# A change to a kernel

A Trainium2 kernel in Tile for eight cores. Each change is traced through the code before it is run; then its result is given, and at the end why.

## The reference

~~~python
import numpy as np
import jax
import jax.numpy as jnp
def _softmax(x, axis=-1):
    return jax.nn.softmax(x, axis=axis)
def _gelu(x):
    return jax.nn.gelu(x, approximate=True)
def _silu(x):
    return jax.nn.silu(x)
def _sigmoid(x):
    return jax.nn.sigmoid(x)
def _layernorm(x, axis=-1, eps=1e-05):
    m = jnp.mean(x, axis=axis, keepdims=True)
    v = jnp.var(x, axis=axis, keepdims=True)
    return (x - m) / jnp.sqrt(v + eps)
def _scatter_add(tgt, idx, src, axis=0):
    return tgt.at[idx].add(src)
def _segment_sum(src, seg, n):
    return jax.ops.segment_sum(src, seg, n)
kernel_name = 'mk_adj_ffn_d1_adj_r2_e3c1ee'
def setup_float32(seed: int=0):
    np.random.seed(seed)
    _w = jnp.asarray
    def _rec_inputs():
        import jax
        import jax.numpy as jnp
        _gk = jax.random.key(0)
        x = -0.0002928 + 1 * jax.random.normal(jax.random.fold_in(_gk, 1), (16, 512, 128), jnp.float32)
        _w = (1.0 + jnp.arange(512, dtype=jnp.float32)) ** (-0.5)
        _w = _w / _w.mean()
        _pij = jnp.clip(0.00390625 * _w[:, None] * _w[None, :], 0.0, 1.0)
        _a = jax.random.uniform(jax.random.fold_in(_gk, 2), (16, 512, 512)) < _pij
        _af = _a.astype(jnp.float32)
        _af = _af * jax.random.uniform(jax.random.fold_in(_gk, 3), (16, 512, 512), jnp.float32, 0.05, 0.999995)
        adj = _af
        return (x, adj)
    x, adj = _rec_inputs()
    def _L0_gnn_setup():
        import jax, jax.numpy as jnp
        import numpy as np
        B, N, D = (4, 2048, 128)
        DENSITY = 0.02
        key = jax.random.key(0)
        kx, ka1, ka2, kwt, kbt, kwh, kth = jax.random.split(key, 7)
        x = jax.random.normal(kx, (B, N, D), dtype=jnp.float32)
        mask = jax.random.uniform(ka1, (B, N, N)) < DENSITY
        vals = jax.random.uniform(ka2, (B, N, N), dtype=jnp.float32)
        adj = jnp.where(mask, vals, 0.0).astype(jnp.float32)
        s = 0.02
        W_t = s * jax.random.normal(kwt, (D, D), dtype=jnp.float32)
        b_t = s * jax.random.normal(kbt, (D,), dtype=jnp.float32)
        W_h = s * jax.random.normal(kwh, (D, D), dtype=jnp.float32)
        theta = s * jax.random.normal(kth, (D, D), dtype=jnp.float32)
        return {'x': x, 'adj': adj, 'W_t': W_t, 'b_t': b_t, 'W_h': W_h, 'theta': theta}
    _L0_gnn_all = _L0_gnn_setup()
    _L0_gnn_in = {k: v for k, v in _L0_gnn_all.items() if k in ('W_t', 'b_t', 'W_h', 'theta')}
    del _L0_gnn_all
    def _L0_ffn_setup():
        import jax, jax.numpy as jnp
        import numpy as np
        B, S, D, F, E, K = (8, 1024, 128, 512, 8, 2)
        key = jax.random.key(0)
        ks = jax.random.split(key, 10)
        s = 0.02
        return {'x': jax.random.normal(ks[0], (B, S, D), dtype=jnp.float32), 'Wr': jax.random.normal(ks[1], (D, E), dtype=jnp.float32) * s, 'W1s': jax.random.normal(ks[2], (D, F), dtype=jnp.float32) * s, 'b1s': jnp.zeros((F,), dtype=jnp.float32), 'W2s': jax.random.normal(ks[3], (F, D), dtype=jnp.float32) * s, 'b2s': jnp.zeros((D,), dtype=jnp.float32), 'W1p': jax.random.normal(ks[4], (E, D, F), dtype=jnp.float32) * s, 'b1p': jnp.zeros((E, F), dtype=jnp.float32), 'W2p': jax.random.normal(ks[5], (E, F, D), dtype=jnp.float32) * s, 'b2p': jnp.zeros((E, D), dtype=jnp.float32)}
    _L0_ffn_all = _L0_ffn_setup()
    _L0_ffn_in = {k: v for k, v in _L0_ffn_all.items() if k in ('Wr', 'W1s', 'b1s', 'W2s', 'b2s', 'W1p', 'b1p', 'W2p', 'b2p')}
    del _L0_ffn_all
    return {'x': x, 'adj': adj, 'L0_gnn_W_t': _L0_gnn_in['W_t'], 'L0_gnn_b_t': _L0_gnn_in['b_t'], 'L0_gnn_W_h': _L0_gnn_in['W_h'], 'L0_gnn_theta': _L0_gnn_in['theta'], 'L0_ffn_Wr': _L0_ffn_in['Wr'], 'L0_ffn_W1s': _L0_ffn_in['W1s'], 'L0_ffn_b1s': _L0_ffn_in['b1s'], 'L0_ffn_W2s': _L0_ffn_in['W2s'], 'L0_ffn_b2s': _L0_ffn_in['b2s'], 'L0_ffn_W1p': _L0_ffn_in['W1p'], 'L0_ffn_b1p': _L0_ffn_in['b1p'], 'L0_ffn_W2p': _L0_ffn_in['W2p'], 'L0_ffn_b2p': _L0_ffn_in['b2p']}
def reference_float32(x, adj, L0_gnn_W_t, L0_gnn_b_t, L0_gnn_W_h, L0_gnn_theta, L0_ffn_Wr, L0_ffn_W1s, L0_ffn_b1s, L0_ffn_W2s, L0_ffn_b2s, L0_ffn_W1p, L0_ffn_b1p, L0_ffn_W2p, L0_ffn_b2p):
    import jax
    import jax.numpy as jnp
    def _L0_gnn_ref(x, adj, W_t, b_t, W_h, theta):
        import jax, jax.numpy as jnp
        import numpy as np
        B, N, D = (4, 2048, 128)
        DENSITY = 0.02
        in_degrees = jnp.sum(adj, axis=-1)
        norm = jnp.power(in_degrees + 1e-06, -0.5)[..., None]
        f_hom = jnp.einsum('bnd,de->bne', x, theta) * norm
        f_hom = jnp.einsum('bnm,bmd->bnd', adj, f_hom) * norm
        f_het = jnp.einsum('bnd,de->bne', x, W_h)
        gate = jax.nn.sigmoid(jnp.einsum('bnd,de->bne', x, W_t) + b_t)
        out = gate * f_hom + (1.0 - gate) * f_het
        return jax.nn.elu(out)
    def _L0_ffn_ref(x, Wr, W1s, b1s, W2s, b2s, W1p, b1p, W2p, b2p):
        import jax, jax.numpy as jnp
        import numpy as np
        B, S, D, F, E, K = (8, 1024, 128, 512, 8, 2)
        gelu = lambda t: jax.nn.gelu(t, approximate=False)
        shared = gelu(x @ W1s + b1s) @ W2s + b2s
        rw = jax.nn.softmax(x @ Wr, axis=-1)
        topw, topi = jax.lax.top_k(rw, K)
        topw = topw / jnp.sum(topw, axis=-1, keepdims=True)
        mask = jnp.sum(jax.nn.one_hot(topi, E, dtype=topw.dtype) * topw[..., None], axis=-2)
        h = gelu(jnp.einsum('bsd,edf->bsef', x, W1p) + b1p)
        priv = jnp.einsum('bsef,efd->bsed', h, W2p) + b2p
        routed = jnp.einsum('bsed,bse->bsd', priv, mask)
        return shared + routed
    x = x + _L0_gnn_ref(_layernorm(x, axis=-1), adj, L0_gnn_W_t, L0_gnn_b_t, L0_gnn_W_h, L0_gnn_theta)
    x = x + _L0_ffn_ref(_layernorm(x, axis=-1), L0_ffn_Wr, L0_ffn_W1s, L0_ffn_b1s, L0_ffn_W2s, L0_ffn_b2s, L0_ffn_W1p, L0_ffn_b1p, L0_ffn_W2p, L0_ffn_b2p)
    return x
_drawn_inputs = setup_float32
def setup_float32(seed=0):
    import zlib
    import numpy as np
    out = dict(_drawn_inputs(seed))
    spreads = {'L0_ffn_b1s': (0.0, 0.8),
     'L0_ffn_b2s': (0.0, 0.8),
     'L0_ffn_b1p': (0.0, 0.8),
     'L0_ffn_b2p': (0.0, 2.0)}
    factors = {'L0_gnn_b_t': 5.716,
     'L0_gnn_W_h': 8.0,
     'L0_ffn_Wr': 8.0,
     'L0_ffn_W1s': 8.0,
     'L0_ffn_W2s': 8.0,
     'L0_ffn_W1p': 8.0,
     'L0_ffn_W2p': 8.0}
    for name, (base, spread) in spreads.items():
        noise = np.random.default_rng([zlib.crc32(name.encode()), seed]).standard_normal(out[name].shape)
        drawn = base * np.exp(spread * noise) if base else spread * noise
        out[name] = jnp.asarray(drawn.astype(out[name].dtype))
    for name, factor in factors.items():
        out[name] = (out[name] * factor).astype(out[name].dtype)
    return out
def setup_inputs():
    return {k: jnp.asarray(v).astype(jnp.bfloat16) for k, v in setup_float32(0).items()}
def reference(**inputs):
    out = reference_float32(**{k: v.astype(jnp.float32) for k, v in inputs.items()})
    return jax.tree.map(lambda v: v.astype(jnp.bfloat16), out)
~~~

## The kernel

This version passes the check below.

~~~python
from contextlib import ExitStack
import concourse.bass as bass
import concourse.tile as tile
from concourse import mybir
from concourse.masks import make_identity, make_upper_triangular
F32 = mybir.dt.float32
BF = mybir.dt.bfloat16
ACTF = mybir.ActivationFunctionType
OP = mybir.AluOpType
PE = mybir.EngineType.PE
C = 104
def input_shard_spec():
    ax = ("core_a", "core_b", "hbm")
    return {"x": (ax, None, None), "adj": (ax, None, None)}
def kernel(tc, ins, outs):
    nc = tc.nc
    out = outs[0]
    with ExitStack() as es:
        cst = es.enter_context(tc.tile_pool(name="cst", bufs=1))
        wrk = es.enter_context(tc.tile_pool(name="wrk", bufs=2))
        hp = es.enter_context(tc.tile_pool(name="hp", bufs=2))
        ps1 = es.enter_context(tc.psum_pool(name="ps1", bufs=4))
        ps2 = es.enter_context(tc.psum_pool(name="ps2", bufs=2))
        ones = cst.tile([128, 512], BF, name="ones")
        nc.vector.memset(ones[:], 1.0)
        ident = cst.tile([128, 128], BF, name="ident")
        make_identity(nc, ident[:])
        neghalf = cst.tile([128, 4], F32, name="neghalf")
        nc.vector.memset(neghalf[:], -0.5)
        eps = cst.tile([128, 2], F32, name="eps")
        nc.vector.memset(eps[:, 0:1], 1e-5)
        nc.vector.memset(eps[:, 1:2], 1e-6)
        upper = cst.tile([128, 128], BF, name="upper")
        make_upper_triangular(nc, upper[:], 1.0, diag=False)
        iota_i = cst.tile([128, C, 4], mybir.dt.int32, name="iota_i")
        nc.gpsimd.iota(iota_i[:], pattern=[[1, C], [0, 4]], base=0, channel_multiplier=0)
        iota = cst.tile([128, C, 4], BF, name="iota")
        nc.vector.tensor_copy(iota[:], iota_i[:])
        x_sb = cst.tile([128, 8, 128], BF, name="x_sb")
        adj_sb = cst.tile([128, 8, 512], BF, name="adj_sb")
        wg = cst.tile([128, 3, 128], BF, name="wg")
        bt = cst.tile([1, 128], BF, name="bt")
        wr = cst.tile([128, 8], BF, name="wr")
        wrl = cst.tile([128, 8], BF, name="wrl")
        wr2 = cst.tile([128, 16], BF, name="wr2")
        nc.gpsimd.memset(wr2[:], 0.0)
        b2 = cst.tile([128, 128], BF, name="b2")
        nc.gpsimd.memset(b2[:], 0.0)
        w1 = cst.tile([128, 9, 512], BF, name="w1")
        w1l = cst.tile([128, 9, 512], BF, name="w1l")
        w2 = cst.tile([128, 9, 4, 128], BF, name="w2")
        def load_x(b, eng):
            eng.dma_start(out=x_sb[:, b * 4:b * 4 + 4, :], in_=ins["x"][b].rearrange("(p i) d -> p i d", i=4))
        def load_adj(b, eng):
            eng.dma_start(out=adj_sb[:, b * 4:b * 4 + 4, :], in_=ins["adj"][b].rearrange("(p i) m -> p i m", i=4))
        load_x(0, nc.sync)
        load_x(1, nc.sync)
        load_adj(0, nc.sync)
        nc.scalar.dma_start(out=wg[:, 2, :], in_=ins["L0_gnn_theta"][:, :])
        load_adj(1, nc.sync)
        nc.scalar.dma_start(out=wg[:, 0, :], in_=ins["L0_gnn_W_t"][:, :])
        nc.scalar.dma_start(out=wg[:, 1, :], in_=ins["L0_gnn_W_h"][:, :])
        nc.scalar.dma_start(out=bt[:], in_=ins["L0_gnn_b_t"][:].rearrange("(o d) -> o d", o=1))
        nc.sync.dma_start(out=wr[:], in_=ins["L0_ffn_Wr"][:, :])
        nc.sync.dma_start(out=wrl[0:127, :], in_=ins["L0_ffn_Wr"][127:128, :].to_broadcast([127, 8]))
        nc.sync.dma_start(out=w1[0:127, 8, :], in_=ins["L0_ffn_W1s"][0:127, :])
        nc.sync.dma_start(out=w1l[0:127, 8, :], in_=ins["L0_ffn_W1s"][127:128, :].to_broadcast([127, 512]))
        nc.sync.dma_start(out=w1[127:128, 8, :], in_=ins["L0_ffn_b1s"][:].rearrange("(o f) -> o f", o=1))
        nc.sync.dma_start(out=w1[127:128, 0:8, :], in_=ins["L0_ffn_b1p"][:, :].rearrange("e (o f) -> o e f", o=1))
        for lo, hi in ((0, 2), (2, 8)):
            nc.sync.dma_start(out=w1[0:127, lo:hi, :], in_=ins["L0_ffn_W1p"][lo:hi, 0:127, :].rearrange("e d f -> d e f"))
            nc.sync.dma_start(out=w1l[0:127, lo:hi, :], in_=ins["L0_ffn_W1p"][lo:hi, 127:128, :].rearrange("e d f -> d e f").to_broadcast([127, hi - lo, 512]))
        nc.sync.dma_start(out=b2[8:16, :], in_=ins["L0_ffn_b2p"][:, :])
        nc.sync.dma_start(out=b2[16:17, :], in_=ins["L0_ffn_b2s"][:].rearrange("(o d) -> o d", o=1))
        nc.sync.dma_start(out=w2[:, 8, :, :], in_=ins["L0_ffn_W2s"][:, :].rearrange("(t p) d -> p t d", p=128))
        for lo, hi in ((0, 2), (2, 5), (5, 8)):
            nc.sync.dma_start(out=w2[:, lo:hi, :, :].rearrange("p e t d -> p (e t) d"), in_=ins["L0_ffn_W2p"][lo:hi].rearrange("e (t p) d -> p (e t) d", p=128))
        adjT = cst.tile([128, 2, 4, 512], BF, name="adjT")
        xn = cst.tile([128, 8, 128], BF, name="xn")
        xnT = cst.tile([128, 8, 128], BF, name="xnT")
        xn2 = cst.tile([128, 8, 128], BF, name="xn2")
        xn2T = cst.tile([128, 8, 128], BF, name="xn2T")
        x1 = cst.tile([128, 8, 128], F32, name="x1")
        nc.vector.memset(xn2[:, :, 127:128], 1.0)
        pmw = cst.tile([128, 8, 20], BF, name="pmw")
        nc.vector.memset(pmw[:], 1.0)
        maskT = cst.tile([128, 8, 128], BF, name="maskT")
        nc.gpsimd.memset(maskT[:], 0.0)
        iota_pi = cst.tile([128, 1], mybir.dt.int32, name="iota_pi")
        nc.gpsimd.iota(iota_pi[:], pattern=[[0, 1]], base=0, channel_multiplier=1)
        iota_p = cst.tile([128, 1], F32, name="iota_p")
        nc.vector.tensor_copy(iota_p[:], iota_pi[:])
        span_i = cst.tile([1, 2, 8, 8], mybir.dt.int32, name="span_i")
        nc.gpsimd.iota(span_i[:, 0], pattern=[[0, 8], [1, 8]], base=1, channel_multiplier=0)
        nc.gpsimd.iota(span_i[:, 1], pattern=[[0, 8], [-1, 8]], base=8, channel_multiplier=0)
        span = cst.tile([1, 2, 64], F32, name="span")
        nc.gpsimd.tensor_copy(span[:], span_i[:].rearrange("o k t e -> o k (t e)"))
        pmd = nc.dram_tensor("pmd", [4, 16, 256], BF)
        warm = ps2.tile([128, 512], F32, name="warm", tag="q")
        for _ in range(9):
            nc.tensor.matmul(warm[:], lhsT=ones[:, 0:128], rhs=ones[:], start=True, stop=True)
        rsd = cst.tile([128, 8], F32, name="rsd")
        nrm = cst.tile([128, 8], F32, name="nrm")
        hnrm = cst.tile([128, 8], F32, name="hnrm")
        st = cst.tile([128, 8, 6], F32, name="st")
        mv = cst.tile([128, 8, 2], F32, name="mv")
        vd = cst.tile([128, 8, 2], F32, name="vd")
        deg = cst.tile([128, 8], F32, name="deg")
        xm1 = cst.tile([128, 8, 128], F32, name="xm1")
        z = cst.tile([128, 8, 128], BF, name="z")
        tg = cst.tile([128, 8, 128], F32, name="tg")
        a2 = cst.tile([128, 8, 128], F32, name="a2")
        gh = cst.tile([128, 8, 128], F32, name="gh")
        oo = cst.tile([128, 8, 128], F32, name="oo")
        nm2 = cst.tile([128, 8], F32, name="nm2")
        junk = cst.tile([128, 1], F32, name="junk")
        rl = cst.tile([128, 8, 128], F32, name="rl")
        tp = cst.tile([128, 4, 128], F32, name="tp")
        ee = cst.tile([128, 8, 128], F32, name="ee")
        ppx = cst.tile([128, 8, 128], F32, name="ppx")
        st2 = cst.tile([128, 8, 6], F32, name="st2")
        mv2 = cst.tile([128, 8, 2], F32, name="mv2")
        ve2 = cst.tile([128, 8], F32, name="ve2")
        rs2 = cst.tile([128, 8], F32, name="rs2")
        V, S, G, T = nc.vector, nc.scalar, nc.gpsimd, nc.tensor
        hold = {}
        def stats(b):
            for t in range(b * 4, b * 4 + 4):
                V.bn_stats(out=st[:, t, :], in_=x_sb[:, t, :])
            for t in range(b * 4, b * 4 + 4):
                V.bn_aggr(out=mv[:, t, :], in_=st[:, t, :])
        def degrees(b):
            pd = ps1.tile([128, 4], F32, name="pd", tag="p")
            for i in range(4):
                for mt in range(4):
                    T.matmul(pd[:, i:i + 1], lhsT=adjT[:, b, mt, i * 128:(i + 1) * 128], rhs=ones[:, 0:1], start=(mt == 0), stop=(mt == 3))
            hold["pd", b] = pd
        def apply_v(t):
            V.tensor_scalar(out=xn[:, t, :], in0=x_sb[:, t, :], scalar1=mv[:, t, 0:1], scalar2=rsd[:, t:t + 1], op0=OP.subtract, op1=OP.mult)
        def apply_g(t):
            G.tensor_scalar(out=xn[:, t, :], in0=x_sb[:, t, :], scalar1=mv[:, t, 0:1], scalar2=rsd[:, t:t + 1], op0=OP.subtract, op1=OP.mult)
        def less1(b):
            for t in range(b * 4, b * 4 + 4):
                G.tensor_scalar(out=xm1[:, t, :], in0=x_sb[:, t, :], scalar1=1.0, scalar2=-1.0, op0=OP.mult, op1=OP.add)
        def adj_t(b, mt):
            pa = ps1.tile([128, 4, 128], BF, name="pa", tag="p")
            for i in range(4):
                T.transpose(pa[:, i, :], adj_sb[:, b * 4 + i, mt::4], ident[:])
            hold["pa", b, mt] = pa
        def adj_t1(mts):
            if "pa1" not in hold:
                pa1 = ps2.tile([128, 4, 4, 128], BF, name="pa1", tag="q")
                hold["pa1"] = pa1
            for mt in mts:
                for i in range(4):
                    T.transpose(hold["pa1"][:, mt, i, :], adj_sb[:, 4 + i, mt::4], ident[:])
        def adj_c1(lo, hi):
            S.copy(adjT[:, 1, lo:hi, :], hold["pa1"][:, lo:hi].rearrange("p m i n -> p m (i n)"))
        def adj_c(b, mt, eng):
            src = hold["pa", b, mt][:].rearrange("p i n -> p (i n)")
            if eng is S:
                S.copy(adjT[:, b, mt, :], src)
            else:
                V.tensor_copy(adjT[:, b, mt, :], src)
        def trans(src, dst, t0, nt, eng):
            pt = ps1.tile([128, nt, 128], BF, name="pt", tag="p")
            for i in range(nt):
                T.transpose(pt[:, i, :], src[:, t0 + i, :], ident[:])
            if eng is S:
                S.copy(dst[:, t0:t0 + nt, :], pt[:])
            else:
                V.tensor_copy(dst[:, t0:t0 + nt, :], pt[:])
        def hom(b):
            pz = ps1.tile([128, 4, 128], F32, name="pz", tag="p")
            for i in range(4):
                T.matmul(pz[:, i, :], lhsT=xnT[:, b * 4 + i, :], rhs=wg[:, 2, :], start=True, stop=True)
            hold["pz", b] = pz
        def zscale(b, eng):
            t0 = b * 4
            if eng is V:
                V.tensor_tensor(out=z[:, t0:t0 + 4, :], in0=hold["pz", b][:], in1=nrm[:, t0:t0 + 4].unsqueeze(2).to_broadcast([128, 4, 128]), op=OP.mult)
            else:
                for i in range(4):
                    S.mul(z[:, t0 + i, :], hold["pz", b][:, i, :], nrm[:, t0 + i:t0 + i + 1])
        def gates(b):
            pth = ps2.tile([128, 4, 256], F32, name="pth", tag="q")
            for i in range(4):
                T.matmul(pth[:, i, :], lhsT=xnT[:, b * 4 + i, :], rhs=wg[:, 0:2, :].rearrange("p k d -> p (k d)"), start=True, stop=False)
                T.matmul(pth[:, i, 0:128], lhsT=ones[0:1, 0:128], rhs=bt[:], start=False, stop=True)
            hold["pth", b] = pth
        def tanh_g(b):
            S.activation(tg[:, b * 4:b * 4 + 4, :], hold["pth", b][:, :, 0:128], ACTF.Tanh, scale=0.5)
        def het(b):
            V.scalar_tensor_tensor(out=a2[:, b * 4:b * 4 + 4, :], in0=tg[:, b * 4:b * 4 + 4, :], scalar=1.0, in1=hold["pth", b][:, :, 128:256], op0=OP.subtract, op1=OP.mult)
        def het_g(b):
            s = slice(b * 4, b * 4 + 4)
            S.copy(hs[:], hold["pth", b][:, :, 128:256])
            G.tensor_tensor(out=a2[:, s, :], in0=tg[:, s, :], in1=hs[:], op=OP.mult)
            G.tensor_tensor(out=a2[:, s, :], in0=a2[:, s, :], in1=hs[:], op=OP.subtract)
        def heat(n):
            if "heat" not in hold:
                hold["heat"] = ps2.tile([128, 512], F32, name="heat", tag="q")
            for _ in range(n):
                T.matmul(hold["heat"][:], lhsT=ones[:, 0:128], rhs=ones[:], start=True, stop=True)
        def agg(b, h):
            ph = ps1.tile([128, 2, 128], F32, name="ph", tag="p")
            for i in range(2):
                n0 = (h * 2 + i) * 128
                for mt in range(4):
                    T.matmul(ph[:, i, :], lhsT=adjT[:, b, mt, n0:n0 + 128], rhs=z[:, b * 4 + mt, :], start=(mt == 0), stop=(mt == 3))
            hold["ph", b, h] = ph
        def half(b, h):
            return slice(b * 4 + h * 2, b * 4 + h * 2 + 2)
        def gain(t):
            G.tensor_scalar(out=tp[:, t - 4, :], in0=tg[:, t, :], scalar1=1.0, scalar2=hnrm[:, t:t + 1], op0=OP.add, op1=OP.mult)
        def mix(b, h):
            s = half(b, h)
            if b:
                V.tensor_tensor(out=gh[:, s, :], in0=tp[:, h * 2:h * 2 + 2, :], in1=hold["ph", b, h][:], op=OP.mult)
                return
            V.scalar_tensor_tensor(out=gh[:, s, :], in0=tg[:, s, :], scalar=1.0, in1=hold["ph", b, h][:], op0=OP.add, op1=OP.mult)
        def osum(b, h):
            s = half(b, h)
            if b:
                G.tensor_tensor(out=oo[:, s, :], in0=gh[:, s, :], in1=a2[:, s, :], op=OP.add)
                return
            for t in range(s.start, s.stop):
                V.scalar_tensor_tensor(out=oo[:, t, :], in0=gh[:, t, :], scalar=hnrm[:, t:t + 1], in1=a2[:, t, :], op0=OP.mult, op1=OP.add)
        def neg(b, h):
            s = half(b, h)
            if b == 0:
                V.tensor_scalar(out=gh[:, s, :], in0=oo[:, s, :], scalar1=0.0, scalar2=-1.0, op0=OP.min, op1=OP.mult)
            else:
                S.activation(gh[:, s, :], oo[:, s, :], ACTF.Relu, scale=-1.0)
        def expo(b, h):
            s = half(b, h)
            S.activation(ee[:, s, :], gh[:, s, :], ACTF.Exp, scale=-1.0)
        def relux(b, h):
            s = half(b, h)
            S.activation(rl[:, s, :], oo[:, s, :], ACTF.Relu)
            G.tensor_tensor(out=ppx[:, s, :], in0=rl[:, s, :], in1=xm1[:, s, :], op=OP.add)
        def resid(b, h):
            s = half(b, h)
            V.tensor_tensor(out=x1[:, s, :], in0=ee[:, s, :], in1=ppx[:, s, :], op=OP.add)
        def stats2(b, h):
            s = half(b, h)
            for t in range(s.start, s.stop):
                V.bn_stats(out=st2[:, t, :], in_=x1[:, t, :])
            for t in range(s.start, s.stop):
                V.bn_aggr(out=mv2[:, t, :], in_=st2[:, t, :])
            V.tensor_scalar(out=ve2[:, s], in0=mv2[:, s, 1], scalar1=1e-5, scalar2=None, op0=OP.add)
            G.tensor_tensor(out=rs2[:, s], in0=ve2[:, s], in1=neghalf[:, 0:2], op=OP.pow)
        def apply2(b, h):
            t = half(b, h).start
            V.scalar_tensor_tensor(out=nm2[:, t:t + 1], in0=mv2[:, t, 0:1], scalar=-1.0, in1=rs2[:, t:t + 1], op0=OP.mult, op1=OP.mult)
            V.tensor_scalar(out=xn2[:, t + 1, 0:127], in0=x1[:, t + 1, 0:127], scalar1=mv2[:, t + 1, 0:1], scalar2=rs2[:, t + 1:t + 2], op0=OP.subtract, op1=OP.mult)
            S.activation(xn2[:, t, 0:127], x1[:, t, 0:127], ACTF.Identity, bias=nm2[:, t:t + 1], scale=rs2[:, t:t + 1])
        def trans2(b, h):
            trans(xn2, xn2T, b * 4 + h * 2, 2, V)
        def wsub(e):
            V.tensor_tensor(out=w1[0:127, e, :], in0=w1[0:127, e, :], in1=w1l[0:127, e, :], op=OP.subtract)
        wrf = cst.tile([128, 8], F32, name="wrf")
        def wsub_g(e):
            G.tensor_tensor(out=w1[0:127, e, :], in0=w1[0:127, e, :], in1=w1l[0:127, e, :], op=OP.subtract)
        def wrsub():
            G.tensor_tensor(out=wrf[0:127, :], in0=wr[0:127, :], in1=wrl[0:127, :], op=OP.subtract)
            G.tensor_copy(wr2[0:127, 0:8], wrf[0:127, :])
            G.tensor_tensor(out=wr2[0:127, 8:16], in0=wrf[0:127, :], in1=wr2[0:127, 0:8], op=OP.subtract)
        lgs = cst.tile([128, 8, 8], F32, name="lgs")
        selb = cst.tile([128, 8, 8], BF, name="selb")
        ovf = cst.tile([128, 8, 8], BF, name="ovf")
        st_ = [cst.tile([128, 16 * C + 96], BF, name=f"slot{k}") for k in range(2)]
        hhs = [cst.tile([128, 8 * C + 24], BF, name=f"hh{k}") for k in range(4)]
        for k in range(2):
            nc.gpsimd.memset(st_[k][:, 16 * C:], 0.0)
        for k in range(4):
            nc.gpsimd.memset(hhs[k][:, 8 * C:], 0.0)
        xgs = [cst.tile([128, 8, C], BF, name=f"xg{k}") for k in range(2)]
        pts = [cst.tile([128, 8, 256], BF, name=f"pts{k}") for k in range(2)]
        pmb = [cst.tile([128, 16, 256], BF, name=f"pmb{k}") for k in range(3)]
        ys = [cst.tile([128, 8, 128], BF, name=f"ys{k}") for k in range(2)]
        for k in range(2):
            nc.gpsimd.memset(ys[k][:], 0.0)
        def route_a(g, ng=1):
            t0, nt = g * 2, ng * 2
            pl = ps1.tile([128, nt, 16], F32, name="pl", tag="p")
            for i in range(nt):
                T.matmul(pl[:, i, :], lhsT=xn2T[:, t0 + i, :], rhs=wr2[:], start=True, stop=True)
            lo = wrk.tile([128, nt, 8], F32, name=f"lo{ng}")
            V.tensor_copy(lo[:], pl[:, :, 8:16])
            V.tensor_tensor(out=lgs[:, t0:t0 + nt, :], in0=pl[:, :, 0:8], in1=lo[:], op=OP.add)
        def route_b(g, ng=1):
            t0, nt = g * 2, ng * 2
            lg = lgs[:, t0:t0 + nt, :]
            top = wrk.tile([128, nt, 8], F32, name=f"top{ng}")
            for i in range(nt):
                V.max(out=top[:, i, :], in_=lgs[:, t0 + i, :])
            V.tensor_tensor(out=selb[:, t0:t0 + nt, :], in0=lg, in1=top[:, :, 1:2].to_broadcast([128, nt, 8]), op=OP.is_ge)
            sm = wrk.tile([128, nt, 1], F32, name=f"sm{ng}")
            V.tensor_tensor(out=sm[:], in0=top[:, :, 0:1], in1=top[:, :, 1:2], op=OP.add)
            dl = wrk.tile([128, nt, 8], F32, name=f"dl{ng}")
            V.scalar_tensor_tensor(out=dl[:], in0=sm[:].to_broadcast([128, nt, 8]), scalar=-0.5, in1=lg, op0=OP.mult, op1=OP.add)
            hold["dl", g] = dl
        def route_t(g, ng=1):
            td = wrk.tile([128, ng * 2, 8], F32, name=f"td{ng}")
            S.activation(td[:], hold["dl", g][:], ACTF.Tanh)
            hold["td", g] = td
        def route_p(g, ng=1):
            t0, nt = g * 2, ng * 2
            s = slice(t0, t0 + nt)
            pq = ps1.tile([128, nt, 8], F32, name="pq", tag="p")
            for i in range(0, nt, 2):
                T.matmul(pq[:, i, :], lhsT=upper[:], rhs=selb[:, t0 + i, :], start=True, stop=True)
                T.matmul(pq[:, i + 1, :], lhsT=upper[:], rhs=selb[:, t0 + i + 1, :], start=True, stop=False)
                T.matmul(pq[:, i + 1, :], lhsT=ones[:, 0:128], rhs=selb[:, t0 + i, :], start=False, stop=True)
            off = wrk.tile([128, nt, 8], F32, name=f"off{ng}")
            V.tensor_scalar(out=off[:], in0=selb[:, s, :], scalar1=-1000.0, scalar2=1000.0, op0=OP.mult, op1=OP.add)
            V.tensor_tensor(out=pmw[:, s, 0:8], in0=pq[:], in1=off[:], op=OP.add)
        def over(g, ng=1):
            s = slice(g * 2, (g + ng) * 2)
            V.scalar_tensor_tensor(out=ovf[:, s, :], in0=pmw[:, s, 0:8], scalar=float(C), in1=selb[:, s, :], op0=OP.is_ge, op1=OP.mult)
        def count():
            pf = ps1.tile([1, 64], F32, name="pf", tag="p")
            T.matmul(pf[:], lhsT=ones[:, 0:1], rhs=ovf[:].rearrange("p t e -> p (t e)"), start=True, stop=True)
            hold["pf"] = pf
        def extent():
            pf = hold["pf"]
            novs = cst.tile([1, 2, 64], F32, name="novs")
            V.scalar_tensor_tensor(out=novs[:], in0=pf[:].unsqueeze(1).to_broadcast([1, 2, 64]), scalar=1.0, in1=span[:], op0=OP.min, op1=OP.mult)
            nov = cst.tile([1, 2], F32, name="nov")
            V.tensor_reduce(out=nov[:], in_=novs[:], axis=mybir.AxisListType.X, op=OP.max)
            novi = cst.tile([1, 2], mybir.dt.int32, name="novi")
            V.tensor_copy(novi[:], nov[:])
            hold["novi"] = novi
            hold["regs"] = nc.alloc_registers("nov")
        def load_n(eng):
            eng.reg_load(hold["regs"][eng.engine], hold["novi"][0:1, 0:1])
        def spill():
            n = nc.snap(hold["regs"], min_val=0, max_val=8, donate=True)
            with tc.If(n > 0, preferred_fallthrough_block=False):
                wov = cst.tile([128, 8, 8], F32, name="wov")
                V.tensor_tensor(out=wov[:], in0=ovf[:], in1=pmw[:, :, 8:16], op=OP.mult)
                sp = cst.tile([128, 8, 128], F32, name="sp")
                V.memset(sp[:], 0.0)
                back = nc.values_load(hold["novi"][0:1, 1:2], min_val=1, max_val=8)
                with tc.For_i(8 - back, n, hint_engines=()) as e:
                    hd = hp.tile([128, 4, 1024], BF, name="hd")
                    for ft in range(4):
                        phh = ps2.tile([128, 2, 512], F32, name="phh", tag="q")
                        for c in range(2):
                            T.matmul(phh[:, c, :], lhsT=w1[:, bass.ds(e, 1), ft * 128:(ft + 1) * 128].squeeze(1), rhs=xn2T[:, c * 4:c * 4 + 4, :].rearrange("p i n -> p (i n)"), start=True, stop=True)
                        S.activation(hd[:, ft, :], phh[:].rearrange("p c n -> p (c n)"), ACTF.Gelu)
                    for c in range(2):
                        py = ps1.tile([128, 4, 128], F32, name="pyd", tag="p")
                        for i in range(4):
                            t = c * 4 + i
                            for ft in range(4):
                                T.matmul(py[:, i, :], lhsT=hd[:, ft, t * 128:(t + 1) * 128], rhs=w2[:, bass.ds(e, 1), ft, :].squeeze(1), start=(ft == 0), stop=(ft == 3))
                        for i in range(4):
                            t = c * 4 + i
                            V.scalar_tensor_tensor(out=sp[:, t, :], in0=py[:, i, :], scalar=wov[:, t, bass.ds(e, 1)], in1=sp[:, t, :], op0=OP.mult, op1=OP.add)
                V.tensor_tensor(out=acc[:], in0=acc[:], in1=sp[:], op=OP.add)
        def route_c(g, ng=1):
            t0, nt = g * 2, ng * 2
            wv = wrk.tile([128, nt, 8], F32, name=f"wv{ng}")
            V.tensor_scalar(out=wv[:], in0=hold["td", g][:], scalar1=0.5, scalar2=0.5, op0=OP.mult, op1=OP.add)
            V.tensor_tensor(out=pmw[:, t0:t0 + nt, 8:16], in0=wv[:], in1=selb[:, t0:t0 + nt, :], op=OP.mult)
        def sgen(g):
            for t in range(2):
                V.tensor_tensor(out=st_[g % 2][:, t * 8 * C:(t + 1) * 8 * C].rearrange("p (q c e) -> p q c e", q=2, e=4), in0=iota[:].unsqueeze(1).to_broadcast([128, 2, C, 4]), in1=pmw[:, g * 2 + t, 0:8].rearrange("p (h e) -> p h e", e=4).unsqueeze(2).to_broadcast([128, 2, C, 4]), op=OP.is_equal)
        def gather(g, hf, eng=None):
            xg = ps1.tile([128, C, 4], F32, name="xg", tag="p")
            for t in range(2):
                T.matmul(xg[:].rearrange("p c e -> p (c e)"), lhsT=xn2[:, g * 2 + t, :], rhs=st_[g % 2][:, (t * 2 + hf) * 4 * C:(t * 2 + hf + 1) * 4 * C], start=(t == 0), stop=(t == 1))
            if eng is V:
                V.tensor_copy(xgs[g % 2][:, hf * 4:hf * 4 + 4, :], xg[:].rearrange("p c e -> p e c"))
            else:
                S.copy(xgs[g % 2][:, hf * 4:hf * 4 + 4, :], xg[:].rearrange("p c e -> p e c"))
        def spread(g, eng=None):
            pp = ps1.tile([17, 2, 128], BF, name="pp", tag="p")
            for t in range(2):
                T.transpose(pp[:, t, :], pmw[:, g * 2 + t, 0:17], ident[:])
            if eng is S:
                S.copy(maskT[0:17, g * 2:g * 2 + 2, :], pp[:])
            else:
                V.tensor_copy(maskT[0:17, g * 2:g * 2 + 2, :], pp[:])
            nc.sync.dma_start(out=pmd[g], in_=maskT[0:16, g * 2:g * 2 + 2, :].rearrange("e t n -> e (t n)"))
            nc.sync.dma_start(out=pmb[g % 3][:].rearrange("p e n -> p (e n)"), in_=pmd[g:g + 1].rearrange("o e n -> o (e n)").to_broadcast([128, 4096]))
        def tpose(g, h, eng):
            s = slice(h * 4, h * 4 + 4)
            V.tensor_scalar(out=pts[g % 2][:, s, :], in0=pmb[g % 3][:, s, :], scalar1=iota_p[:, 0:1], scalar2=None, op0=OP.is_equal)
            eng.tensor_tensor(out=pts[g % 2][:, s, :], in0=pts[g % 2][:, s, :], in1=pmb[g % 3][:, 8 + h * 4:12 + h * 4, :], op=OP.mult)
        def em1(g, p):
            phh = ps2.tile([128, 2, 512], F32, name="phh", tag="q")
            for k in range(2):
                for ft in range(4):
                    T.matmul(phh[:, k, ft * C:(ft + 1) * C], lhsT=w1[:, 2 * p + k, ft * 128:(ft + 1) * 128], rhs=xgs[g % 2][:, 2 * p + k, :], start=True, stop=True)
            hh = hhs[(g * 4 + p) % 4]
            S.activation(hh[:, 0:8 * C].rearrange("p (k n) -> p k n", k=2), phh[:, :, 0:4 * C], ACTF.Gelu)
        def em2(g, p):
            hh = hhs[(g * 4 + p) % 4]
            py = ps1.tile([128, 2, 128], F32, name="py", tag="p")
            for k in range(2):
                for ft in range(4):
                    T.matmul(py[:, k, :], lhsT=hh[:, (k * 4 + ft) * C:(k * 4 + ft) * C + 128], rhs=w2[:, 2 * p + k, ft, :], start=(ft == 0), stop=(ft == 3))
            V.tensor_copy(ys[g % 2][0:C, 2 * p:2 * p + 2, :], py[0:C])
        def scat(g):
            po = ps1.tile([128, 2, 128], F32, name="po", tag="p")
            for t in range(2):
                T.matmul(po[:, t, :], lhsT=maskT[:, g * 2 + t, :], rhs=b2[:], start=True, stop=False)
                for e in range(8):
                    T.matmul(po[:, t, :], lhsT=pts[g % 2][:, e, t * 128:(t + 1) * 128], rhs=ys[g % 2][:, e, :], start=False, stop=(e == 7))
            V.tensor_tensor(out=fin[g][:], in0=po[:], in1=acc[:, g * 2:g * 2 + 2, :], op=OP.add)
        acc = x1
        fin = [cst.tile([128, 2, 128], BF, name=f"fin{g}") for g in range(4)]
        every = [cst.tile([128, 8, 256], BF, name=f"every{g}") for g in range(4)]
        def shm1(b, fp, act=True):
            if fp == 0:
                hold["hsh", b] = hp.tile([128, 4, 512], BF, name="hsh")
            phh = ps2.tile([128, 2, 512], F32, name="phh", tag="q")
            for k in range(2):
                ft = fp * 2 + k
                T.matmul(phh[:, k, :], lhsT=w1[:, 8, ft * 128:(ft + 1) * 128], rhs=xn2T[:, b * 4:b * 4 + 4, :].rearrange("p i n -> p (i n)"), start=True, stop=True)
            hold["phs", b, fp] = phh
            if act:
                shm1_a(b, fp)
        def shm1_a(b, fp):
            S.activation(hold["hsh", b][:, fp * 2:fp * 2 + 2, :], hold["phs", b, fp][:], ACTF.Gelu)
        def shm2(b, h):
            hsh = hold["hsh", b]
            py = ps1.tile([128, 2, 128], F32, name="pys", tag="p")
            for i in range(2):
                n0 = (h * 2 + i) * 128
                for ft in range(4):
                    T.matmul(py[:, i, :], lhsT=hsh[:, ft, n0:n0 + 128], rhs=w2[:, 8, ft, :], start=(ft == 0), stop=(ft == 3))
            s = half(b, h)
            V.tensor_tensor(out=acc[:, s, :], in0=py[:], in1=acc[:, s, :], op=OP.add)
        def ship(pieces):
            cut = [(g, slice(lo, hi)) for g, lo, hi in pieces]
            with tc.collective(replica_groups=[list(range(8))], shared_outs=[every[g][p] for g, p in cut], sems=len(cut)) as cc:
                incs = []
                for (g, p), recv in zip(cut, cc.sems):
                    incs.append(cc.remote_dma_broadcast_einops(every[g][p], fin[g][p].rearrange("p t d -> p (t d)"), remote_sem=recv, repeat="R p f -> S p R f"))
                for (g, p), recv, inc in zip(cut, cc.sems, incs):
                    cc.wait_inc(recv, inc, acquire=[every[g][p]])
            for k, (g, p) in enumerate(cut):
                b, g0 = g // 2, g % 2
                eng = nc.scalar if g == 3 and p.start else nc.sync
                eng.dma_start(out=out[:, :, :].rearrange("(r b) (p i) d -> b p r (i d)", i=4, b=2)[b, p, :, g0 * 256:g0 * 256 + 256], in_=every[g][p])
        es.enter_context(tc.manual_schedule(engines={PE, mybir.EngineType.Activation, mybir.EngineType.DVE, mybir.EngineType.Pool}))
        stats(0)
        stats(1)
        S.activation(vd[:, :, 0], mv[:, :, 1], ACTF.Sqrt, bias=eps[:, 0:1])
        for mt in range(4):
            adj_t(0, mt)
        for mt in range(3):
            adj_c(0, mt, S)
        S.mul(wg[:, 1, :], wg[:, 1, :], -0.5)
        V.reciprocal(out=rsd[:], in_=vd[:, :, 0])
        for t in range(4):
            apply_v(t)
        for t in range(4, 8):
            apply_g(t)
        less1(0)
        less1(1)
        wrsub()
        adj_c(0, 3, V)
        trans(xn, xnT, 0, 4, V)
        adj_t1([0])
        degrees(0)
        hom(0)
        gates(0)
        adj_t1([1, 2, 3])
        S.activation(vd[:, 0:4, 1], hold["pd", 0][:], ACTF.Sqrt, bias=eps[:, 1:2])
        V.reciprocal(out=nrm[:, 0:4], in_=vd[:, 0:4, 1])
        V.tensor_scalar(out=hnrm[:, 0:4], in0=nrm[:, 0:4], scalar1=0.5, scalar2=None, op0=OP.mult)
        zscale(0, V)
        wsub(8)
        wsub(0)
        tanh_g(0)
        agg(0, 0)
        agg(0, 1)
        het(0)
        wsub(1)
        trans(xn, xnT, 4, 4, V)
        adj_c1(0, 2)
        adj_c1(2, 4)
        mix(0, 0)
        osum(0, 0)
        neg(0, 0)
        mix(0, 1)
        osum(0, 1)
        neg(0, 1)
        heat(2)
        hom(1)
        degrees(1)
        gates(1)
        S.activation(vd[:, 4:8, 1], hold["pd", 1][:], ACTF.Identity, bias=eps[:, 1:2])
        G.tensor_tensor(out=nrm[:, 4:8], in0=vd[:, 4:8, 1], in1=neghalf[:], op=OP.pow)
        expo(0, 0)
        relux(0, 0)
        G.tensor_scalar(out=hnrm[:, 4:8], in0=nrm[:, 4:8], scalar1=0.5, scalar2=0.0, op0=OP.mult, op1=OP.add)
        tanh_g(1)
        expo(0, 1)
        relux(0, 1)
        zscale(1, S)
        heat(4)
        agg(1, 0)
        agg(1, 1)
        heat(3)
        resid(0, 0)
        stats2(0, 0)
        gain(4)
        gain(5)
        resid(0, 1)
        stats2(0, 1)
        gain(6)
        gain(7)
        apply2(0, 0)
        het(1)
        mix(1, 0)
        trans2(0, 0)
        heat(2)
        osum(1, 0)
        apply2(0, 1)
        mix(1, 1)
        route_a(0)
        osum(1, 1)
        heat(1)
        trans2(0, 1)
        neg(1, 0)
        relux(1, 0)
        expo(1, 0)
        neg(1, 1)
        relux(1, 1)
        expo(1, 1)
        route_b(0)
        route_t(0)
        S.activation(junk[:], eps[:, 0:1], ACTF.Gelu)
        shm1(0, 0, act=False)
        for e in range(2, 5):
            wsub_g(e)
        route_p(0)
        sgen(0)
        route_c(0)
        route_a(1)
        heat(3)
        gather(0, 0, V)
        shm1_a(0, 0)
        gather(0, 1)
        resid(1, 0)
        stats2(1, 0)
        em1(0, 0)
        route_b(1)
        spread(0, S)
        shm1(0, 1)
        route_t(1)
        wsub_g(5)
        resid(1, 1)
        stats2(1, 1)
        wsub_g(6)
        wsub_g(7)
        route_p(1)
        em1(0, 1)
        apply2(1, 0)
        em2(0, 0)
        sgen(1)
        shm2(0, 0)
        em1(0, 2)
        apply2(1, 1)
        em2(0, 1)
        gather(1, 0, V)
        gather(1, 1)
        trans2(1, 0)
        trans2(1, 1)
        route_c(1)
        em1(0, 3)
        route_a(2, 2)
        spread(1, S)
        route_b(2, 2)
        em2(0, 2)
        em1(1, 0)
        route_t(2, 2)
        shm2(0, 1)
        em1(1, 1)
        route_p(2, 2)
        over(0, 4)
        em2(0, 3)
        sgen(2)
        em1(1, 2)
        count()
        em2(1, 0)
        route_c(2, 2)
        extent()
        shm1(1, 0)
        em2(1, 1)
        tpose(0, 0, G)
        tpose(0, 1, G)
        em1(1, 3)
        spread(2, S)
        spread(3, S)
        gather(2, 0)
        gather(2, 1)
        em2(1, 2)
        for eng in (S, G, nc.sync, T, V):
            load_n(eng)
        spill()
        sgen(3)
        tpose(1, 0, V)
        tpose(1, 1, V)
        em1(2, 0)
        em2(1, 3)
        shm1(1, 1)
        em1(2, 1)
        scat(0)
        em2(2, 0)
        scat(1)
        ship([(0, 0, 128), (1, 0, 128)])
        shm2(1, 0)
        gather(3, 0)
        gather(3, 1)
        em1(2, 2)
        em2(2, 1)
        tpose(2, 0, V)
        shm2(1, 1)
        em1(2, 3)
        em2(2, 2)
        tpose(2, 1, V)
        em1(3, 0)
        em2(2, 3)
        em1(3, 1)
        tpose(3, 0, V)
        scat(2)
        em2(3, 0)
        em1(3, 2)
        em2(3, 1)
        tpose(3, 1, V)
        em1(3, 3)
        em2(3, 2)
        em2(3, 3)
        scat(3)
        ship([(2, 0, 128), (3, 0, 64), (3, 64, 128)])
~~~

## The check

Each version is built for the chip and then run in the instruction-level simulator with its race detector on. The run must end, and the outputs must be finite and agree with the reference within bounds. A version can fail by a data race, a semaphore race, a deadlock, NaN or inf, wrong values, a read of memory that it has not written, or a refusal by the build. The simulator fills memory that was never written with NaN and refuses most reads of bytes that still belong to an earlier tile. Tile gives a tile its slot at its first write; tiles of one tag take their slots in the order in which the code first writes them, while other ready work may be reordered; a deadlock over slots is found when the kernel is built.

## Change 1, to the kernel above

~~~diff
--- before.py
+++ after.py
@@ -277,7 +277,7 @@
             nc.gpsimd.memset(hhs[k][:, 8 * C:], 0.0)
         xgs = [cst.tile([128, 8, C], BF, name=f"xg{k}") for k in range(2)]
         pts = [cst.tile([128, 8, 256], BF, name=f"pts{k}") for k in range(2)]
-        pmb = [cst.tile([128, 16, 256], BF, name=f"pmb{k}") for k in range(3)]
+        pmb = [cst.tile([128, 16, 256], BF, name=f"pmb{k}") for k in range(4)]
         ys = [cst.tile([128, 8, 128], BF, name=f"ys{k}") for k in range(2)]
         for k in range(2):
             nc.gpsimd.memset(ys[k][:], 0.0)
@@ -344,7 +344,7 @@
                 V.memset(sp[:], 0.0)
                 back = nc.values_load(hold["novi"][0:1, 1:2], min_val=1, max_val=8)
                 with tc.For_i(8 - back, n, hint_engines=()) as e:
-                    hd = hp.tile([128, 4, 1024], BF, name="hd")
+                    hd = cst.tile([128, 4, 1024], BF, name="hd")
                     for ft in range(4):
                         phh = ps2.tile([128, 2, 512], F32, name="phh", tag="q")
                         for c in range(2):
@@ -385,11 +385,11 @@
             else:
                 V.tensor_copy(maskT[0:17, g * 2:g * 2 + 2, :], pp[:])
             nc.sync.dma_start(out=pmd[g], in_=maskT[0:16, g * 2:g * 2 + 2, :].rearrange("e t n -> e (t n)"))
-            nc.sync.dma_start(out=pmb[g % 3][:].rearrange("p e n -> p (e n)"), in_=pmd[g:g + 1].rearrange("o e n -> o (e n)").to_broadcast([128, 4096]))
+            nc.sync.dma_start(out=pmb[g][:].rearrange("p e n -> p (e n)"), in_=pmd[g:g + 1].rearrange("o e n -> o (e n)").to_broadcast([128, 4096]))
         def tpose(g, h, eng):
             s = slice(h * 4, h * 4 + 4)
-            V.tensor_scalar(out=pts[g % 2][:, s, :], in0=pmb[g % 3][:, s, :], scalar1=iota_p[:, 0:1], scalar2=None, op0=OP.is_equal)
-            eng.tensor_tensor(out=pts[g % 2][:, s, :], in0=pts[g % 2][:, s, :], in1=pmb[g % 3][:, 8 + h * 4:12 + h * 4, :], op=OP.mult)
+            V.tensor_scalar(out=pts[g % 2][:, s, :], in0=pmb[g][:, s, :], scalar1=iota_p[:, 0:1], scalar2=None, op0=OP.is_equal)
+            eng.tensor_tensor(out=pts[g % 2][:, s, :], in0=pts[g % 2][:, s, :], in1=pmb[g][:, 8 + h * 4:12 + h * 4, :], op=OP.mult)
         def em1(g, p):
             phh = ps2.tile([128, 2, 512], F32, name="phh", tag="q")
             for k in range(2):
@@ -585,20 +585,20 @@
         em1(1, 1)
         route_p(2, 2)
         over(0, 4)
+        route_c(2, 2)
         em2(0, 3)
         sgen(2)
         em1(1, 2)
+        spread(2, S)
+        spread(3, S)
         count()
+        tpose(0, 0, G)
         em2(1, 0)
-        route_c(2, 2)
+        tpose(0, 1, G)
         extent()
         shm1(1, 0)
         em2(1, 1)
-        tpose(0, 0, G)
-        tpose(0, 1, G)
         em1(1, 3)
-        spread(2, S)
-        spread(3, S)
         gather(2, 0)
         gather(2, 1)
         em2(1, 2)
@@ -606,36 +606,36 @@
             load_n(eng)
         spill()
         sgen(3)
-        tpose(1, 0, V)
-        tpose(1, 1, V)
+        tpose(1, 0, G)
         em1(2, 0)
         em2(1, 3)
+        tpose(1, 1, V)
         shm1(1, 1)
         em1(2, 1)
+        gather(3, 0)
+        gather(3, 1)
         scat(0)
+        em1(2, 2)
         em2(2, 0)
+        em1(2, 3)
         scat(1)
         ship([(0, 0, 128), (1, 0, 128)])
-        shm2(1, 0)
-        gather(3, 0)
-        gather(3, 1)
-        em1(2, 2)
         em2(2, 1)
-        tpose(2, 0, V)
-        shm2(1, 1)
-        em1(2, 3)
+        tpose(2, 0, G)
+        em1(3, 0)
         em2(2, 2)
         tpose(2, 1, V)
-        em1(3, 0)
+        em1(3, 1)
         em2(2, 3)
-        em1(3, 1)
-        tpose(3, 0, V)
+        shm2(1, 0)
+        tpose(3, 0, G)
+        em1(3, 2)
         scat(2)
         em2(3, 0)
-        em1(3, 2)
+        em1(3, 3)
         em2(3, 1)
+        shm2(1, 1)
         tpose(3, 1, V)
-        em1(3, 3)
         em2(3, 2)
         em2(3, 3)
         scat(3)
~~~

### Trace

1. Hunks in order.
   - (a) `pmb` becomes four [128,16,256] BF tiles instead of three, 8192 bytes per partition each.
   - (b) `hd` ([128,4,1024] BF, 8192 bytes) moves from `hp` (bufs=2) to `cst` (bufs=1).
   - (c) `spread` and `tpose` index `pmb[g]` instead of `pmb[g % 3]`.
   - (d) In the first reordered block, `route_c(2, 2)`, `spread(2, S)`, `spread(3, S)` and `tpose(0, *, G)` move up. Touched: `pmw`, `maskT`, `pmd`, `pmb`, `pts[0]`, PSUM tag "p".
   - (e) After `spill()`, `tpose(1..3, 0)` use G, `gather(3, *)`, several `em1` and the `shm2(1, *)` move. Touched: `xgs[1]`, `hhs`, `pts`, `ys`, `acc`, tags "p" and "q".

2. Space for (a) and (b). Growth is 8192 for `pmb`. `hp` drops 2 x 8192 and `cst` gains 8192, so the net is zero if a tag reserves `bufs` slots. The total lies near the limit, so it is added up.
   - `cst` through `w2`: 43360.
   - `adjT` and the four xn tiles add 16384, giving 59744. `x1`, `pmw`, `maskT`, iota and span tiles give 67296.
   - From `rsd` to `rs2`: 104992. With `wrf`, `lgs`, `selb`, `ovf`: 105536.
   - `st_` 7040, `hhs` 4 x 1728, `xgs` 3328, `pts` 8192 give 131008.
   - `pmb` 32768, `ys` 4096, nov tiles 576, `wov`+`sp`+`hd` 12544, `fin` 2048, `every` 16384 give 199424.
   - `hp` now holds 2 x 4096 for `hsh`: 207616. `wrk` is about 2432: 210048.

   The Trainium skill's SBUF page gives about 208 KiB usable. It fits by about 2,800, and under slot reservation the old total was the same 210048.

3. `hd` with one slot inside `tc.For_i`. Could iteration e+1's Gelu overwrite `hd` while iteration e's matmuls read it? The body is traced once, so only one `hd` tile exists in either pool. The back edge carries a drain and an all-engine barrier by default, and `iteration_sync` is not changed. Within the body, `S.activation(hd[:, ft, :], ...)` precedes the `lhsT=hd[...]` reads by a tracked dependency. All four ft and all 1024 columns are written before t runs 0..7.

4. `pmb[g]`, g=0..3, against four tiles: every index exists. `spread(g)` writes `pmb[g]` before each `tpose(g, *)`: 0 and 1 are spread long before, 2 and 3 in hunk (d). Group 3 formerly reused group 0's buffer; it now has its own, so moving `spread(3)` above `tpose(0)` destroys nothing. With the old modulo this move would have been fatal.

5. Does `spread(2)` read finished `pmw`? It transposes columns 0:17 of tiles 4,5, and `spread(3)` tiles 6,7. Columns 0:8 come from `route_p(2, 2)`, which covers 4..7. Columns 8:16 come from `route_c(2, 2)`, also 4..7, now emitted before both spreads. Column 16 is 1.0 from the memset. `route_c` reads `td` from `route_t(2, 2)`, emitted earlier on S. `over(0, 4)` reads only columns 0:8, so its place before `route_c` is harmless.

6. Slots in tag "p", four, under fixed engine order. A cycle would need a tile whose last reader is emitted after the first write of the tile four later. First block: `pq`, `py(0,3)`, `pp2`, `pp3`, `pf`, `py(1,0)`, then `extent` reads `pf`. Only `py(1,0)` lies between `pf` and its reader. Other tiles here are consumed inside the same call. V runs `pq` add, `py(0,3)` copy, sgen, `tpose(0,0)`, `py(1,0)` copy; the tpose waits for `pmb[0]`, fed by the earlier `spread(0)`. Emission order is thus a valid completion order.

7. Tag "q", two slots. Every `em1` and both `shm1(1, *)` (act=True) call their Gelu at once, so `em1(2,2)`, `em1(2,3)`, `em1(3,0)` in new places each wait only for earlier S work. No deadlock arises there.

8. `hhs[p]` is shared by all groups, so `em1(g+1,p)` must follow `em2(g,p)`.
   - Group 2: `em2(1,0)`, `em2(1,1)`, `em2(1,2)` precede `em1(2,0)`, `em1(2,1)`, `em1(2,2)`; `em2(1,3)` precedes `em1(2,3)`.
   - Group 3: `em2(2,0)` precedes `em1(3,0)`; `em2(2,1)` precedes `em1(3,1)`; `em2(2,2)` precedes `em1(3,2)`; `em2(2,3)` precedes `em1(3,3)`.

   The tightest is the last group, and each pair holds.

9. `xgs[1]`: `gather(3)` overwrites it after `em1(1,3)`, its last reader for group 1, and before `em1(3,0)`. `st_[1]`: `sgen(3)` follows `gather(1)` and precedes `gather(3)`. `st_[0]` is rebuilt after `gather(0)` and before `gather(2)`.

10. `pts[0]`: `tpose(2, 0, G)` comes after `scat(0)`, and `tpose(2, 1, V)` before `scat(2)`. `pts[1]`: `tpose(3, 0, G)` comes after `scat(1)`, and `tpose(3, 1, V)` before `scat(3)`. `ys[0]`: `scat(0)` precedes `em2(2, 0)`, and `em2(2,3)` precedes `scat(2)`. `ys[1]`: `em2(1,3)` precedes `scat(1)`, which precedes `em2(3,0)`.

11. `acc`: does `scat(2)` see the shared expert? `shm2(1, 0)` adds tiles 4,5 before it; `shm2(1, 1)` adds 6,7 before `scat(3)`. Both follow `shm1(1, 1)`. The spill adds to `acc` in V order earlier; sums commute up to rounding.

12. New Pool operands: `eng.tensor_tensor` with `pts` and `pmb`, both SBUF BF, no PSUM; the skill bars Pool from PSUM. It is elementwise on the same partitions, so the cross-core hazard does not apply, and the V compare before it is a tracked dependency.

13. Pool after the first `ship`: if its wait sits on Pool, `tpose(2, 0, G)` stalls until all eight cores send. Sends need `scat(0)` and `scat(1)`, whose inputs are emitted before the ship; no core's send depends on the stalled multiply. Where the wait is placed is not printed, but either placement leaves no cycle.

14. Weighing: nothing was found to fail. The riskiest new access is `spread(3, S)` ahead of `tpose(0, *)`, closed by `pmb[g]` with `range(4)` and by `route_c(2, 2)` placed before it. Remaining doubt lies in the tight SBUF total. The forecast is a pass.

Verdict before the run: it passes the check (chance of passing: 90 in 100).

### Result

The version passed the check.

## Why change 1 passed

A near version gave wrong values:

~~~text
AssertionError: relative error 1.204977e-01 > 2e-2
assert 0.12049768524650536 < 0.02
~~~

From that version to this one:

~~~diff
--- before.py
+++ after.py
@@ -278,5 +278,5 @@
         xgs = [cst.tile([128, 8, C], BF, name=f"xg{k}") for k in range(2)]
         pts = [cst.tile([128, 8, 256], BF, name=f"pts{k}") for k in range(2)]
-        pmb = [cst.tile([128, 16, 256], BF, name=f"pmb{k}") for k in range(3)]
+        pmb = [cst.tile([128, 16, 256], BF, name=f"pmb{k}") for k in range(4)]
         ys = [cst.tile([128, 8, 128], BF, name=f"ys{k}") for k in range(2)]
         for k in range(2):
@@ -345,5 +345,5 @@
                 back = nc.values_load(hold["novi"][0:1, 1:2], min_val=1, max_val=8)
                 with tc.For_i(8 - back, n, hint_engines=()) as e:
-                    hd = hp.tile([128, 4, 1024], BF, name="hd")
+                    hd = cst.tile([128, 4, 1024], BF, name="hd")
                     for ft in range(4):
                         phh = ps2.tile([128, 2, 512], F32, name="phh", tag="q")
@@ -386,9 +386,9 @@
                 V.tensor_copy(maskT[0:17, g * 2:g * 2 + 2, :], pp[:])
             nc.sync.dma_start(out=pmd[g], in_=maskT[0:16, g * 2:g * 2 + 2, :].rearrange("e t n -> e (t n)"))
-            nc.sync.dma_start(out=pmb[g % 3][:].rearrange("p e n -> p (e n)"), in_=pmd[g:g + 1].rearrange("o e n -> o (e n)").to_broadcast([128, 4096]))
+            nc.sync.dma_start(out=pmb[g][:].rearrange("p e n -> p (e n)"), in_=pmd[g:g + 1].rearrange("o e n -> o (e n)").to_broadcast([128, 4096]))
         def tpose(g, h, eng):
             s = slice(h * 4, h * 4 + 4)
-            V.tensor_scalar(out=pts[g % 2][:, s, :], in0=pmb[g % 3][:, s, :], scalar1=iota_p[:, 0:1], scalar2=None, op0=OP.is_equal)
-            eng.tensor_tensor(out=pts[g % 2][:, s, :], in0=pts[g % 2][:, s, :], in1=pmb[g % 3][:, 8 + h * 4:12 + h * 4, :], op=OP.mult)
+            V.tensor_scalar(out=pts[g % 2][:, s, :], in0=pmb[g][:, s, :], scalar1=iota_p[:, 0:1], scalar2=None, op0=OP.is_equal)
+            eng.tensor_tensor(out=pts[g % 2][:, s, :], in0=pts[g % 2][:, s, :], in1=pmb[g][:, 8 + h * 4:12 + h * 4, :], op=OP.mult)
         def em1(g, p):
             phh = ps2.tile([128, 2, 512], F32, name="phh", tag="q")
~~~

The riskiest place is the earlier `spread(3, S)`. The new order issues `spread(2, S)` and `spread(3, S)` before `tpose(0, 0, G)` and `tpose(0, 1, G)`. Each spread broadcasts one group's ranks and weights into a `pmb` tile, which `tpose` of the same group reads later.

With `range(4)` and `pmb[g]`, groups 0 to 3 own four tiles, so group 0's data survives. The rule comes from the code: a buffer written before the last read of its former contents must be a different buffer. Tile keeps conflicting accesses to a buffer in the order written, but cannot restore data overwritten in that order.

The near version has the same order with three tiles and `g % 3`. There 3 % 3 = 0, so `spread(3)` replaces group 0's rows in `pmb[0]`. `tpose(0, *)` then builds `pts[0]` from group 3's tokens and weights, and `scat(0)` spreads group 0's expert outputs by them. Every access is ordered and every byte written, hence finite wrong values: `relative error 1.204977e-01 > 2e-2`. The message names no buffer; the differing lines do.

In the first kernel both `tpose(0, *)` calls preceded `spread(3, S)`, which protected the modulo. Moving `hd` to `cst` does not bear on the values; it offsets the fourth tile's 8192 bytes.

On a chip. No chip run of this version is shown, and a pass in the simulator leaves that open.

The trace in hindsight. The forecast was right. Step 4 decided it: "With the old modulo this move would have been fatal" is exactly the near version's run. Step 5 closed the other half, since `route_c(2, 2)` writes columns 8:16 before both spreads. Step 2 recounts with small tiles padded to 32 bytes: 210048 before and after, about 2,800 below the usable space; the pass settles only that the build found space. Step 13 left the wait's place open; `cc.wait_inc` by default executes nothing and holds no engine, so that wait never stalls `tpose(2, 0, G)` on Pool.

To carry over. When a producer into a rotating buffer is moved earlier, list for each index modulo the count whether the last read of the old contents still comes before the new write; ordered accesses can still deliver the wrong group's data.
